# A change to a kernel

A Trainium2 kernel in raw Bass. Each change is traced through the code before it is run; then its result is given, and at the end why.

## The inputs

From the reference program:

~~~python
kernel_name = 'mk_decoder_postln_d2_seqx_r4_7ba8ce'
~~~

The reference program's inputs, by name, type and shape:

~~~text
x: float32 [4, 512, 256]
ctx_1024: float32 [4, 512, 256]
L0_attn_W_el: float32 [256, 24]
L0_attn_b_el: float32 [24]
L0_attn_W_le: float32 [24, 256]
L0_attn_b_le: float32 [256]
L0_xattn_Wq_c: float32 [256, 256]
L0_xattn_bq_c: float32 [256]
L0_xattn_Wk_s: float32 [256, 256]
L0_xattn_bk_s: float32 [256]
L0_xattn_Wv_s: float32 [256, 256]
L0_xattn_bv_s: float32 [256]
L0_xattn_Wq_s: float32 [256, 256]
L0_xattn_bq_s: float32 [256]
L0_xattn_Wk_c: float32 [256, 256]
L0_xattn_bk_c: float32 [256]
L0_xattn_Wv_c: float32 [256, 256]
L0_xattn_bv_c: float32 [256]
L0_xattn_Wg: float32 [256, 512]
L0_xattn_bg: float32 [256]
L0_ffn_combine_weights: float32 [2048, 8]
L0_ffn_top_idx: int32 [512, 8]
L0_ffn_W1: float32 [8, 256, 1024]
L0_ffn_b1: float32 [8, 1024]
L0_ffn_W2: float32 [8, 1024, 256]
L0_ffn_b2: float32 [8, 256]
L1_attn_Wq: float32 [256, 256]
L1_attn_bq: float32 [256]
L1_attn_Wk: float32 [256, 256]
L1_attn_bk: float32 [256]
L1_attn_Wv: float32 [256, 256]
L1_attn_bv: float32 [256]
L1_attn_Wo: float32 [256, 256]
L1_attn_bo: float32 [256]
L1_xattn_Wq: float32 [256, 1024]
L1_xattn_Wk: float32 [256, 1024]
L1_xattn_Wv: float32 [256, 1024]
L1_xattn_Wo: float32 [1024, 256]
L1_xattn_bo: float32 [256]
L1_ffn_gate_weight: float32 [32, 256]
L1_ffn_gate_up_proj: float32 [32, 384, 256]
L1_ffn_down_proj: float32 [32, 256, 192]
~~~

## The kernel

This version passes the check below. Parts that the changes do not touch are left out, as marked.

~~~python
from contextlib import ExitStack
import numpy as np
import concourse.bass as bass
from concourse import mybir
f32, f32r, bf16, i32 = mybir.dt.float32, mybir.dt.float32r, mybir.dt.bfloat16, mybir.dt.int32
ACT = mybir.ActivationFunctionType
ALU = mybir.AluOpType
AX = mybir.AxisListType
P = 128
B, S, D = 4, 512, 256
NT = B * S // P
TB = S // P
DC = D // P
EPS = 1e-5
E0, C0, F0 = 8, 512, 1024
FC0, CT0 = F0 // P, C0 // P
H1 = 16
E1, F1, CAP, TOPK = 32, 192, 256, 8
FH = F1 // 2
CT1 = CAP // P
GW = D + E0
FRACTAL = (2, 4, 8, 16, 32)
CREDIT = 1024
class Mark:
    def __init__(self, sem, k, section):
        self.sem, self.k, self.section = sem, k, section
class prev:
    def __init__(self, name):
        self.name = name
class Queue:
    def __init__(self, nc, ctx):
        self.nc, self.ctx = nc, ctx
        self.eng = {"pe": nc.tensor, "dve": nc.vector, "act": nc.scalar, "pool": nc.gpsimd, "sp": nc.sync}
        self.sems, self.base = {}, {}
        self.fence = ctx.enter_context(nc.semaphore("s_fence"))
        for e in ("pe", "dve", "act", "pool"):
            self._sem(e)
        self.section, self.ops, self.count, self.names, self.past = 0, [], {}, {}, {}
    def _sem(self, name, credit=CREDIT):
        if name not in self.sems:
            self.sems[name] = self.ctx.enter_context(self.nc.semaphore("s_" + name))
            self.base[name] = credit
            if credit:
                self.nc.sync.sem_inc(self.sems[name], credit)
    def _add(self, e, sem, by, fn, after, name, plain=False):
# ... lines 46 to 52 left out
        while rest:
# ... lines 54 to 56 left out
            else:
                flat.append(a)
        self.ops.append((e, sem, by, fn, [a for a in flat if a is not None], plain))
        return mark
    def op(self, e, fn, *after, name=None, inc=True, plain=False):
        return self._add(e, e if inc else None, 1, fn, after, name, plain)
    def dma(self, e, stream, fn, *after, name=None):
        self._sem(stream, 0 if e == "pool" else CREDIT)
        return self._add(e, stream, 16, fn, after, name, plain=e != "act")
    def _value(self, mark, n):
        base, per, times = self.past[mark.section]
        return base[mark.sem] + (times - 1) * per.get(mark.sem, 0) + mark.k
    def flush(self, n=None):
        ops, per, base = self.ops, self.count, dict(self.base)
        names, me, eng = self.names, self.section, self.eng
        outer, todo = {}, []
        for e, sem, by, fn, after, plain in ops:
            waits = []
            for a in after:
                lag = isinstance(a, prev)
                if lag and n is None:
                    continue
                a = names[a.name] if lag else a
                for mark in a if isinstance(a, list) else [a]:
                    if mark.section == me:
                        waits.append((mark.sem, mark.k - lag * per[mark.sem]))
                        assert base[mark.sem] + waits[-1][1] > 0, (mark.sem, mark.k)
                    else:
                        outer[e, mark.sem] = max(outer.get((e, mark.sem), 0), self._value(mark, n))
            todo.append((e, sem, by, fn, waits, plain))
        for (e, s), v in outer.items():
            eng[e].wait_ge(self.sems[s], v)
        def emit(i):
            at, seen = {}, {}
            for e, sem, by, fn, waits, plain in todo:
                need = {}
                for s, k in waits:
                    need[s] = max(k, need.get(s, k))
                for s in need if n is not None else ():
                    if (e, s) not in at:
                        at[e, s] = eng[e].snap(i * per[s] + base[s])
                for s, k in need.items():
                    if seen.get((e, s), -1 << 30) >= k:
                        continue
                    seen[e, s] = k
                    if n is None:
                        eng[e].wait_ge(self.sems[s], base[s] + k)
                    else:
                        eng[e].wait_ge(self.sems[s], at[e, s] + k)
                        if plain:
                            eng[e].sem_inc(self.fence, 1)
                ins = fn(i)
                if sem:
                    ins.then_inc(self.sems[sem], by)
        if n is None:
            emit(None)
        else:
            with self.nc.Fori(0, n) as i:
                emit(i)
        for s, c in per.items():
            self.base[s] += c * (n or 1)
        self.past[me] = (base, per, n or 1)
        self.section += 1
        self.ops, self.count, self.names = [], {}, {}
    def barrier(self):
        self.flush()
        for e in self.eng.values():
            for s, sem in self.sems.items():
                if self.base[s] not in (0, CREDIT):
                    e.wait_ge(sem, self.base[s])
def program(nc, T, out, phases=9, dbg=None):
    ctx = ExitStack()
    with ctx:
        ctx.enter_context(nc.allow_non_contiguous_dma(reason="broadcasts and small tables"))
        build(nc, ctx, T, out, phases)
def build(nc, ctx, T, out, phases):
    q = Queue(nc, ctx)
    V, A, PE, G, SP = nc.vector, nc.scalar, nc.tensor, nc.gpsimd, nc.sync
    used = {}
    def sb(name, shape, dt=f32, where=ctx):
        used[name] = used.get(name, 0) + 1
        if used[name] > 1:
            name += "_use%d" % used[name]
        return where.enter_context(nc.sbuf_tensor(name, shape, dt))[tuple(slice(None) for _ in shape)]
    bank = [ctx.enter_context(nc.psum_tensor(f"bank{k}", [P, 512], f32))[:, :] for k in range(8)]
    rows_d = nc.dram_tensor("rows_scratch", (B * S, GW), f32, kind="Internal").ap()
    acc_d = nc.dram_tensor("acc_scratch", (B * S, D), f32, kind="Internal").ap()
    hop_d = nc.dram_tensor("hop_scratch", (2, 2, DC, P, S), f32, kind="Internal").ap()
    slot_d = nc.dram_tensor("slot_scratch", (2, E1 * CAP), f32, kind="Internal").ap()
    X_all = sb("X", [P, TB + NT + TB, D])
    X = X_all[:, TB:TB + NT, :]
    ident = sb("ident", [P, P])
# ... lines 149 to 155 left out
    mhalf = sb("mhalf", [P, TB])
    load = q.dma("sp", "d_x", lambda i: SP.dma_start(X, T["x"].rearrange("(t p) d -> p t d", p=P)))
    load_id = q.dma("sp", "d_id", lambda i: SP.dma_start(ident, T["ident"]))
    c_half = q.op("pool", lambda i: G.memset(mhalf, -0.5))
    pad = q.op("pool", lambda i: G.memset(X_all[:, 0:TB, :], 0.0), c_half)
    q.op("pool", lambda i: G.memset(X_all[:, TB + NT:, :], 0.0), pad)
    def bank_free(k):
        return q.names.get("bank%d" % k) or prev("bank%d" % k)
    def bank_read(k, mark):
        q.names["bank%d" % k] = mark
    def batch_rows(i):
        return X[:, bass.ds(i * TB, TB), :]
    def take_batch(*after, pair=None):
        got = q.op("dve", lambda i: V.tensor_copy(xs, batch_rows(i)), *after, prev("summed_all"), prev("xs_read"))
        ready = []
        for c in range(DC):
            for t in range(TB):
                m = q.op("pe", lambda i, c=c, t=t: PE.transpose(bank[c][:, t * P:(t + 1) * P], xs[:, t, c * P:(c + 1) * P], ident),
                         got, bank_free(c), inc=t == TB - 1, name="xs_read")
            if pair is not None:
                ready.append(split(cut(pair, slice(None), c), bank[c], m, free=[prev("xT_read")], name="xT%d" % c))
                bank_read(c, ready[-1])
# ... lines 178 to 185 left out
    def norm_tile(t, ps, *after, extra=None, x_of=lambda i, t: xs[:, t, :]):
        a = q.op("dve", lambda i: V.tensor_tensor(summed[:, t, :], ps, x_of(i, t), ALU.add),
                 *after, prev("normed"), name="summed%d" % t)
        if extra is not None:
            a = q.op("dve", lambda i: V.tensor_tensor(summed[:, t, :], summed[:, t, :], extra, ALU.add), a)
        s = q.op("dve", lambda i: V.bn_stats(stats[:, t, :], summed[:, t, :]), a)
        return a, q.op("dve", lambda i: V.bn_aggr(mv[:, t, :], stats[:, t, :]), s, prev("veps"), name="summed_all", plain=True)
    def norm_batch(m, where):
        v = q.op("pool", lambda i: G.tensor_scalar(veps, mv[:, :, 1], EPS, None, ALU.add), m, name="veps", plain=True)
        r = q.op("pool", lambda i: G.tensor_tensor(rstd, veps, mhalf, ALU.pow), v, c_half)
        for t in range(TB):
            last = q.op("dve", lambda i, t=t: V.tensor_scalar(where(i, t), summed[:, t, :], mv[:, t, 0:1], rstd[:, t:t + 1],
                                                             ALU.subtract, ALU.mult), r, name="normed")
        return last
    def rows_of_next(i):
        return X_all[:, bass.ds(i * TB + 2 * TB, TB), :] if i is not None else X[:, 0:TB, :]
    def rows_before(i, t):
        return X_all[:, bass.ds(i * TB + t, 1), :].rearrange("p a d -> p (a d)") if i is not None else X[:, NT - TB + t, :]
    def to_X(i, t):
        return X[:, bass.ds(i * TB + t, 1), :].rearrange("p a d -> p (a d)")
    with ExitStack() as ph:
# ... lines 207 to 218 left out
        CW = sb("CW", [P, DC, 24], where=ph)
# ... lines 220 to 301 left out
    def parts(name, shape, where):
        return tuple(sb(name + x, shape, f32r, where=where) for x in ("_hi", "_lo"))
    def f32_of(ap):
        return ap.bitcast(f32)
    def split(pair, src, *after, free=(), e="act", name=None):
        if e == "act":
            a = q.op("act", lambda i: A.activation(pair[0], src, ACT.Copy), *after, *free)
        else:
            a = q.op("dve", lambda i: V.tensor_copy(pair[0], src), *after, *free)
        return q.op("dve", lambda i: V.tensor_tensor(pair[1], src, f32_of(pair[0]), ALU.subtract), a, *after, *free, name=name)
    def terms(lhs, rhs):
        return [(lhs[0], rhs[0]), (lhs[0], rhs[1]), (lhs[1], rhs[0])]
    def product(out, pairs, *after, name=None, first=True, last=True):
        seq = [t for p in pairs for t in terms(*p)]
        for n, (lhs, rhs) in enumerate(seq):
            m = q.op("pe", lambda i, lhs=lhs, rhs=rhs, n=n: PE.matmul(out, lhs, rhs, start=first and n == 0, stop=last and n == len(seq) - 1),
                     *after, inc=n == len(seq) - 1, name=name)
        return m
    def cut(pair, *idx):
        return tuple(p[idx] for p in pair)
    def weights_in(pair, stage, src, free, k=0):
        m = q.dma("sp", "d_stage%d" % k, lambda i: SP.dma_start(stage, src), free)
        return split(pair, stage, m, e="act")
    S_BANKS, T_BANKS, O_BANKS, M_BANK = (0, 1, 2), (3, 4), (5, 6), 7
    T_LAG, PV_LAG = 5, 6
    def attend(buf, scores, values, jobs, before=None, after=None):
# ... lines 328 to 381 left out
        def __init__(self, where, share=0):
            self.share = share
            self.P = [sb("P%d" % k, [P, TB, S], where=where) for k in range(2)]
            self.PT = [parts("PT%d" % k, [P, S], where) for k in range(3)]
            self.nmax = sb("nmax", [P, 8], where=where)
            self.rsum = sb("rsum", [P, 8], where=where)
            self.rinv = sb("rinv", [P, 8], where=where)
    def low_part(pair, full, name):
        q.op("dve", lambda i: V.tensor_tensor(pair[1], full, f32_of(pair[0]), ALU.subtract), q.names[name + "_hi"], name=name)
        q.names["full_read"] = q.names[name]
    def project(w, src, c, full, pair, bias, scale, ready, free, name, bk=M_BANK, low=True):
        m = product(bank[bk], [(cut(w, slice(None), k, slice(c * P, (c + 1) * P)), cut(src, slice(None), k)) for k in range(DC)],
                    ready, bank_free(bk), name=name + "_in")
        m = q.op("dve", lambda i: V.tensor_scalar(full, bank[bk], bias if bias is not None else 0.0, scale, ALU.add, ALU.mult), m,
                 q.names.get("full_read") or prev("full_read"))
        bank_read(bk, m)
        if not low:
            return q.op("act", lambda i: A.activation(pair[0], full, ACT.Copy), m, free, name=name + "_hi")
        m = split(pair, full, m, free=[free], name=name)
        q.names["full_read"] = m
        return m
    with ExitStack() as ph:
# ... lines 404 to 413 left out
        QK = [[parts("%s%d" % (n, d), [P, DC, S], ph) for n in ("QT", "KT")] for d in range(2)]
        VV = [parts("VV%d" % d, [P, TB, D], ph) for d in range(2)]
# ... lines 416 to 429 left out
        SC = D ** -0.5
# ... lines 431 to 444 left out
        def scores0(h, j):
            Q, K = QK[h]
            return [t for c in range(DC) for t in terms(cut(Q, slice(None), c, slice(j * P, (j + 1) * P)), cut(K, slice(None), c))], ready[h]
        def values0(h, kt):
            w = [ready["V", h, 0], ready["V", h, 1], ready["V", 1, 0], ready["V", 1, 1]]
            w += [bank_free(k) for k in O_BANKS] if kt == 0 else []
            return [(cut(VV[h], slice(None), kt, slice(c * P, (c + 1) * P)), O_BANKS[c], kt == 0, kt == TB - 1) for c in range(DC)], w
        def after0(h, m):
            for c in range(DC):
                r = q.op("act", lambda i, c=c: A.activation(cT[:, DC * h + c, :], bank[O_BANKS[c]], ACT.Identity, bias=bias0[:, 3 * h + 2, c:c + 1], scale=1.0),
                         m, prev("mixed"), name="bank%d" % O_BANKS[c])
                ready.setdefault(("out", h), []).append(r)
                ready.setdefault(("outp", h), []).append(split(cut(cTp, slice(None), DC * h + c), cT[:, DC * h + c, :], r, free=[prev("gate_in")]))
# ... lines 458 to 478 left out
        q.flush(B)
        q.barrier()
    if phases <= 2:
        return finish(q, out, X, SP)
    all_stats = sb("all_stats", [P, NT, 6])
    all_mv = sb("all_mv", [P, NT, 2])
    all_rstd = sb("all_rstd", [P, 2, NT])
    def norm_from_acc(result=None):
        quarter = [slice(k * TB, (k + 1) * TB) for k in range(B)]
        half_all = q.op("pool", lambda i: G.memset(all_rstd[:, 1, :], -0.5))
        for k in range(B):
            e, issuer = (("sp", SP), ("act", A))[k % 2]
            ld = q.dma(e, "d_acc%d" % k, lambda i, k=k, issuer=issuer: issuer.dma_start(X[:, quarter[k], :], acc_d.rearrange("(t p) d -> p t d", p=P)[:, quarter[k], :]))
            for t in range(NT)[quarter[k]]:
                q.op("dve", lambda i, t=t: V.bn_stats(all_stats[:, t, :], X[:, t, :]), ld, name="bn%d" % t)
            for t in range(NT)[quarter[k]]:
                m = q.op("dve", lambda i, t=t: V.bn_aggr(all_mv[:, t, :], all_stats[:, t, :]), q.names["bn%d" % t])
            m = q.op("pool", lambda i, k=k: G.tensor_scalar(all_rstd[:, 0, quarter[k]], all_mv[:, quarter[k], 1], EPS, None, ALU.add), m)
            q.op("pool", lambda i, k=k: G.tensor_tensor(all_rstd[:, 0, quarter[k]], all_rstd[:, 0, quarter[k]], all_rstd[:, 1, quarter[k]], ALU.pow), m, half_all, name="rstd%d" % k)
        for k in range(B):
            for t in range(NT)[quarter[k]]:
                m = q.op("dve", lambda i, t=t: V.tensor_scalar(X[:, t, :], X[:, t, :], all_mv[:, t, 0:1], all_rstd[:, 0, t:t + 1], ALU.subtract, ALU.mult), q.names["rstd%d" % k])
            if result is not None:
                e, issuer = (("sp", SP), ("act", A))[k % 2]
                q.dma(e, "d_out%d" % (k % 2), lambda i, k=k, issuer=issuer: issuer.dma_start(result.rearrange("(t p) d -> p t d", p=P)[:, quarter[k], :], X[:, quarter[k], :]), m)
        q.barrier()
    with ExitStack() as ph:
        W1 = [sb("W1_%d" % b, [P, DC, F0], where=ph) for b in range(2)]
        W2 = [sb("W2_%d" % b, [P, FC0, D], where=ph) for b in range(2)]
        b1 = sb("b1", [P, E0 * FC0], where=ph)
        b2 = sb("b2", [P, E0 * D], where=ph)
        idx_all = sb("idx_all", [P, (E0 + 2) * CT0], i32, where=ph)
        tok_col = sb("tok_col", [P, E0 * CT0], where=ph)
        tok_row = sb("tok_row", [P, E0 * C0], i32, where=ph)
        lower = sb("lower", [P, P], where=ph)
        idx = [sb("idx%d" % b, [P, CT0], i32, where=ph) for b in range(2)]
        rows = [sb("rows%d" % b, [P, CT0, GW], where=ph) for b in range(2)]
        wcol = [sb("wcol%d" % b, [P, CT0], where=ph) for b in range(2)]
        GT = [sb("GT%d" % b, [P, DC, C0], where=ph) for b in range(2)]
        hT = [sb("hT%d" % b, [P, FC0, C0], where=ph) for b in range(2)]
        same = [sb("same%d" % b, [P, CT0, P], where=ph) for b in range(2)]
        junk = sb("junk", [P, P], where=ph)
        again = sb("again", [P, 2 * CT0], where=ph)
        sidx = [sb("sidx%d" % b, [P, CT0], i32, where=ph) for b in range(2)]
        wv = [sb("wv%d" % b, [P, D], where=ph) for b in range(2)]
        merged = [sb("merged%d" % b, [P, CT0, D], where=ph) for b in range(2)]
        for dst, src in ((b1, T["b1"]), (b2, bass.AP(T["b2"].tensor, 0, [[0, P], [1, E0 * D]])), (lower, T["lower"])):
            w_in = q.dma("act", "d_w0", lambda i, dst=dst, src=src: A.dma_start(dst, src))
        i_in = q.dma("pool", "d_g0", lambda i: G.dma_start(idx_all[:, 0:E0 * CT0], T["idx"]))
        padded = [i_in, q.op("pool", lambda i: G.memset(idx_all[:, E0 * CT0:], 0))]
        j_in = q.dma("pool", "d_g1", lambda i: G.dma_start(tok_row, bass.AP(T["tok"].tensor, 0, [[0, P], [1, E0 * C0]])))
        rows_in = [q.dma("sp", "d_rows", lambda i: SP.dma_start(rows_d[:, D:GW], T["combine"])),
                   q.dma("pool", "d_sc1", lambda i: G.dma_start(rows_d.rearrange("(t p) d -> p t d", p=P)[:, :, 0:D], X))]
        acc_in = q.dma("pool", "d_sc0", lambda i: G.dma_start(acc_d.rearrange("(t p) d -> p t d", p=P), X))
        tok_f = q.op("dve", lambda i: V.tensor_copy(tok_col, idx_all[:, 0:E0 * CT0]), i_in)
        q.flush()
        def gather0(i, b, rows_free):
            m = q.op("pool", lambda _, b=b, i=i: G.tensor_copy(idx[b], idx_all[:, i(_, b)]), padded, rows_free, q.names.get("gathered%d" % b))
            for t in range(CT0):
                q.dma("pool", "d_g%d" % b, lambda _, b=b, t=t: G.indirect_dma_start(rows[b][:, t, :], None, rows_d, bass.IndirectOffsetOnAxis(ap=idx[b][:, t:t + 1], axis=0)),
                      m, rows_in, rows_free, name="gathered%d" % b)
        for b in range(2):
            gather0(lambda _, b: slice(b * CT0, (b + 1) * CT0), b, None)
        q.flush()
        for b in range(2):
            for dst, name in ((W1[b], "W1"), (W2[b], "W2")):
                w = q.dma("sp", "d_e%d" % b, lambda i, b=b, dst=dst, name=name: SP.dma_start(dst, T[name][bass.ds(2 * i + b, 1)].rearrange("a p c f -> p (a c) f")), prev("W_read%d" % b))
            g = prev("gathered%d" % b)
            for c in range(DC):
                for t in range(CT0):
                    m = q.op("pe", lambda i, b=b, t=t, c=c: PE.transpose(bank[c][:, t * P:(t + 1) * P], rows[b][:, t, c * P:(c + 1) * P], ident),
                             g, (q.names["GT%d" % c] if b else prev("GT%d" % c)), inc=t == CT0 - 1)
                m_t = m
# ... lines 552 to 558 left out
            for t in range(CT0):
                a = q.op("dve", lambda i, b=b, t=t: V.tensor_scalar(same[b][:, t, :], tok_row[:, bass.ds((2 * i + b) * C0 + t * P, P)], tok_col[:, bass.ds((2 * i + b) * CT0 + t, 1)], None, ALU.is_equal),
                         tok_f, j_in, prev("same_read%d" % b))
                m = q.op("dve", lambda i, b=b, t=t: V.scalar_tensor_tensor(junk, tok_row[:, bass.ds((2 * i + b) * C0 + t * P, P)], tok_col[:, bass.ds((2 * i + b) * CT0 + t, 1)], lower,
                                                                        ALU.is_equal, ALU.mult, accum_out=again[:, t:t + 1]), w_in, q.names.get("junk") or prev("junk"), name="junk")
            m = q.op("dve", lambda i: V.tensor_scalar(again[:, CT0:2 * CT0], again[:, 0:CT0], 0.0, float(1 << 16), ALU.is_gt, ALU.mult), m)
# ... lines 565 to 572 left out
            for t in range(CT0):
# ... lines 574 to 585 left out
                a = q.op("dve", lambda i, b=b, t=t, bm=bm: V.tensor_copy(merged[b][:, t, :], bank[bm][:, 0:D]), m3, prev("stored%d" % b), name="mg%d" % (t % 2))
                q.dma("pool", "d_sc%d" % b, lambda i, b=b, t=t: G.indirect_dma_start(acc_d, bass.IndirectOffsetOnAxis(ap=sidx[b][:, t:t + 1], axis=0), merged[b][:, t, :], None,
                                                                           compute_op=ALU.add, bounds_check=B * S - 1, oob_is_err=False),
                      a, found, acc_in, q.names.get("stored") or prev("stored"), name="stored")
            q.names["stored%d" % b] = q.names["stored"]
        q.flush(E0 // 2)
        q.barrier()
    norm_from_acc()
    if phases <= 3:
        return finish(q, out, X, SP)
    MAX_BANKS, ST_BANKS, OUT_BANKS, ROW_BANK, SPARE_BANK = (0, 1), (2, 3), (4, 5), 6, 7
    OUT_LAG = 9
    ROWS = 96
    MAX_ROW = 64
    STEPS = TB * H1
    def at(name):
        return q.names.get(name) or prev(name)
    def attend_heads(lags, buf, maxima, row, scores, values, after, events, loop=True):
        ROW_LAG, ST_LAG, OUT_LAG = lags
        def group(bk, pairs, *after, name):
            for n, (lhs, rhs) in enumerate(pairs):
                m = q.op("pe", lambda i, lhs=lhs, rhs=rhs, n=n: PE.matmul(bank[bk], lhs, rhs, start=n == 0, stop=n == len(pairs) - 1),
                         *after, inc=n == len(pairs) - 1, name=name)
            return m
        def now(s, lag):
            u = s - lag
            return u if loop and u >= 0 else u + STEPS if u < 0 else None
        for s in range(STEPS if loop else STEPS // 2):
# ... lines 614 to 622 left out
            if u is not None:
# ... lines 624 to 628 left out
                PT = buf.PT[u % len(buf.PT)]
# ... lines 630 to 660 left out
            for T_, of_next, f in events:
                if (T_ % STEPS == s) if loop else (T_ - STEPS == s and not of_next):
                    f()
    class HeadBuffers:
        def __init__(self, where, n, n_parts=0):
            self.PT = [sb("ST%d" % k, [P, S], where=where) for k in range(n)]
            self.PTp = [parts("STp%d" % k, [P, S], where) for k in range(n_parts)]
            self.nmax = sb("nmax1", [P, 2 * TB], where=where)
            for ap in (*self.PT, self.nmax, *(f32_of(x) for p in self.PTp for x in p)):
                q.op("dve", lambda i, ap=ap: V.memset(ap, 1.0))
        def open_sum(self, values, out_lag):
            h, kt = divmod(STEPS - out_lag, TB)
            lhs, bk, first, last, ready = values(h, kt)
            rhs = self.PTp[0][0] if self.PTp else self.PT[0]
            q.op("pe", lambda i: PE.matmul(bank[bk], rhs[:, 0:P], rhs, start=True, stop=False))
    def out_base(t, bo, row):
        q.op("dve", lambda i: V.tensor_tensor(summed[:, t, :], row(i, t), bo, ALU.add), at("normed%d" % t), name="summed%d" % t)
    def out_products(attT, Wo, ready, tiles, chunks, name):
        for t in tiles:
            half = bank[SPARE_BANK][:, (t % 2) * D:(t % 2 + 1) * D]
            for g in chunks:
                q.op("pe", lambda i, t=t, g=g, half=half: PE.matmul(half, attT[:, g, t * P:(t + 1) * P], Wo[:, g, :], start=g == chunks[0], stop=g == chunks[-1]),
                     ready, bank_free(SPARE_BANK), inc=g == chunks[-1], name=name)
        for t in tiles:
            q.names["out%d" % t] = q.names[name]
    def out_sum(t):
        half = bank[SPARE_BANK][:, (t % 2) * D:(t % 2 + 1) * D]
        q.op("dve", lambda i: V.tensor_tensor(summed[:, t, :], half, summed[:, t, :], ALU.add), at("out%d" % t), at("summed%d" % t), name="bank%d" % SPARE_BANK)
        q.names["summed%d" % t] = q.names["bank%d" % SPARE_BANK]
    def out_stats(t):
        s_ = q.op("dve", lambda i: V.bn_stats(stats[:, t, :], summed[:, t, :]), at("summed%d" % t))
        q.names["to_aggregate%d" % t] = s_
    def out_mean(t):
        q.op("dve", lambda i: V.bn_aggr(mv[:, t, :], stats[:, t, :]), at("to_aggregate%d" % t), at("veps"), at("normed%d" % (TB - 1)), name="mv", plain=True)
    def out_rstd():
        v = q.op("pool", lambda i: G.tensor_scalar(veps, mv[:, :, 1], EPS, None, ALU.add), at("mv"), [at("normed%d" % t) for t in range(TB)], name="veps", plain=True)
        q.op("pool", lambda i: G.tensor_tensor(rstd, veps, mhalf, ALU.pow), v, name="rstd")
    def out_norm(t):
        q.op("dve", lambda i: V.tensor_scalar(rows_before(i, t), summed[:, t, :], mv[:, t, 0:1], rstd[:, t:t + 1], ALU.subtract, ALU.mult), at("rstd"), name="normed%d" % t)
    def norm_events(T_):
        return [*((T_ + t, lambda t=t: out_stats(t)) for t in range(TB)), *((T_ + t + 1, lambda t=t: out_mean(t)) for t in range(TB)),
                (T_ + TB + 1, out_rstd), *((T_ + TB + 3 + t, lambda t=t: out_norm(t)) for t in range(TB))]
    with ExitStack() as ph:
        LAGS = (4, 7, 9)
        DONE = STEPS - 1 + LAGS[2]
        HD, HG = D // H1, 2
        BLOCK, ONE, LO = P // HG, HD, 2 * HD
# ... lines 708 to 721 left out
        Vone = sb("Vone", [P, TB, H1, P], f32r, where=ph)
        gathered_o = [sb("gathered_o%d" % k, [P, S], where=ph) for k in range(2)]
        sums = sb("sums", [P, TB, HG], where=ph)
        att = sb("att", [P, TB, D], where=ph)
        attT = turned
        for dst, src in ((Wo, T["Wo1"]), (bqkv, T["bqkv"]), (cs, T["cs"]), (bo, bass.AP(T["bo1"].tensor, 0, [[0, P], [1, D]])),
                         (bv, bass.AP(T["bv1"].tensor, 0, [[0, P], [1, D]]))):
            w_in = q.dma("act", "d_w0", lambda i, dst=dst, src=src: A.dma_start(dst, src))
        z = None
        for r in (rows_q, rows_k):
            z = q.op("pool", lambda i, r=r: G.memset(f32_of(r[MAX_ROW:ROWS]), 0.0), z)
        z = q.op("pool", lambda i: G.memset(f32_of(rows_k[MAX_ROW:MAX_ROW + 1]), 1.0), z)
        z = q.op("dve", lambda i: V.memset(f32_of(Vone), 0.0))
        def head_columns(g, n, k):
            return bass.AP(Vone.tensor, Vone.offset + g * HG * P + n, [Vone.ap[0], [H1 * P, TB], [P + BLOCK, HG], [1, k]])
        for g in range(H1 // HG):
            z = q.op("dve", lambda i, g=g: V.memset(f32_of(head_columns(g, ONE, 1)), 1.0), z)
        w_done = []
        for k, (t, n) in enumerate(((Wq, "Wq1"), (Wk, "Wk1"), (Wv, "Wv1"))):
            w_done.append(weights_in(t, stage[k % 2], T[n], w_done[0] if k == 2 else None, k % 2))
        q.barrier()
        Vc = sb("Vc", [P, TB, D], where=ph)
        prep = {}
        def take():
            prep["xs"] = q.op("dve", lambda i: V.tensor_copy(xs, rows_of_next(i)), prev("xs_read"), prev("turned0"), prev("turned1"))
        def turn(c):
            for t in range(TB):
                m = q.op("pe", lambda i, c=c, t=t: PE.transpose(bank[SPARE_BANK][:, t * P:(t + 1) * P], xs[:, t, c * P:(c + 1) * P], ident),
                         prep["xs"], bank_free(SPARE_BANK), inc=t == TB - 1, name="xs_read")
            prep["xT", c] = q.op("act", lambda i, c=c: A.activation(xT[:, c, :], bank[SPARE_BANK], ACT.Copy), m, prev("xT_read"), name="bank%d" % SPARE_BANK)
        def rope(c):
            x_in = [prep["xT", 0], prep["xT", 1]]
            b = q.op("pool", lambda i, c=c: G.tensor_tensor(part[:, c, :], xT[:, 1, :], cs[:, 1 - c, :], ALU.mult), x_in, q.names["xs_read"], prev("turned%d" % c), plain=True)
            a = q.op("dve", lambda i, c=c: V.tensor_tensor(turned[:, c, :], xT[:, 0, :], cs[:, c, :], ALU.mult), x_in, prev("turned_read%d" % c), at("att_read"))
            prep["mul", c] = a, b
            q.names["xT_read"] = [a, b] + (list(prep["mul", 0]) if c else [])
        def rope_end(c):
            m = q.op("dve", lambda i, c=c: V.tensor_tensor(turned[:, c, :], turned[:, c, :], part[:, c, :], ALU.add if c else ALU.subtract), *prep["mul", c], name="turned%d" % c)
            prep["src", c] = split(cut(srcp, slice(None), c), turned[:, c, :], m, free=[prev("src_read")], name="turned_read%d" % c)
        def to_stack(n, g):
            w, scale = ((Wq, HD ** -0.5), (Wk, 1.0))[n]
            project(w, srcp, g, full, cut(qkp, slice(None), g), bqkv[:, n, g:g + 1], scale, [prep["src", 0], prep["src", 1]], [at("hopped0"), at("hopped1")], "qk%d%d" % (n, g), bk=SPARE_BANK, low=False)
        def to_stack_low(n, g):
            low_part(cut(qkp, slice(None), g), full, "qk%d%d" % (n, g))
        def hop_out(n):
            for p in range(2):
                q.dma("sp", "d_hop%d" % n, lambda i, p=p: SP.dma_start(hop_d[n, p].rearrange("g r s -> r g s"), f32_of(qkp[p])),
                      q.names["qk%d0" % n], q.names["qk%d1" % n], at("rows_in0"), at("rows_in1"), name="hopped%d" % n)
        def stack_in(half):
            hs = slice(half * H1 // 2, (half + 1) * H1 // 2)
            stream = "d_stack%d" % half
            after = [at("second%d" % h) for h in range(H1)[hs]]
            q.dma("pool", stream, lambda i: G.dma_start(rows_q[MAX_ROW:MAX_ROW + 1, hs], T["zeros"]), after)
            for n, (dst, order) in enumerate(((rows_q, (0, 1, 0, 1)), (rows_k, (0, 0, 1, 1)))):
                for k, p in enumerate(order):
                    q.dma("pool", stream, lambda i, n=n, k=k, p=p, dst=dst: G.dma_start(dst[k * 16:(k + 1) * 16, hs], hop_d[n, p, half].rearrange("(h f) s -> f h s", f=16)),
                          at("hopped0"), at("hopped1"), after, name="rows_in%d" % half)
        def v_in(t):
            m = product(bank[SPARE_BANK][:, 0:D], [(cut(srcp, slice(None), c, slice(t * P, (t + 1) * P)), cut(Wv, slice(None), c)) for c in range(DC)],
                        prep["src", 0], prep["src", 1], bank_free(SPARE_BANK), name="src_read")
            q.names["Vc"] = q.op("dve", lambda i, t=t: V.tensor_tensor(Vc[:, t, :], bank[SPARE_BANK][:, 0:D], bv, ALU.add), m, [at("Vone%d" % g) for g in range(H1 // HG)], name="bank%d" % SPARE_BANK)
        def v_place(g):
            last = (g + 1) * HG * TB - 1
            hi, lo = head_columns(g, 0, HD), head_columns(g, LO, HD)
            src = Vc[:, :, g * HG * HD:(g + 1) * HG * HD].rearrange("p t (k f) -> p t k f", k=HG)
            a = q.op("dve", lambda i: V.tensor_copy(hi, src), at("Vc"), at("pv%d" % last))
            q.op("dve", lambda i: V.tensor_tensor(lo, src, f32_of(hi), ALU.subtract), a, name="Vone%d" % g)
        prepare = [(16, take), (18, lambda: turn(0)), (19, lambda: turn(1)), (21, lambda: rope(0)), (22, lambda: rope(1)), (24, lambda: rope_end(0)), (25, lambda: rope_end(1)),
                   (28, lambda: to_stack(0, 0)), (31, lambda: to_stack(0, 1)), *((T_ + 2, lambda n=n, g=g: to_stack_low(n, g)) for T_, n, g in ((28, 0, 0), (31, 0, 1), (34, 1, 0), (37, 1, 1))), (33, lambda: hop_out(0)), (34, lambda: to_stack(1, 0)), (37, lambda: to_stack(1, 1)), (39, lambda: hop_out(1)),
                   *((40 + 2 * t, lambda t=t: v_in(t)) for t in range(TB)),
                   (47, lambda: stack_in(0)), (STEPS + LAGS[1], lambda: stack_in(1)),
                   *((max(48 + g, (g + 1) * HG * TB + LAGS[2]), lambda g=g: v_place(g)) for g in range(H1 // HG))]
        for T_, f in sorted(prepare, key=lambda e: e[0]):
            f()
        q.barrier()
        def maxima_r(h, j):
            return [(rows_q[:, h, j * P:(j + 1) * P], rows_k[:, h, :])], at("rows_in%d" % (h // 8))
        def row_r(h):
            return rows_q[MAX_ROW:MAX_ROW + 1, h, :]
        def scores_r(h, kt):
            return [(rows_k[:, h, kt * P:(kt + 1) * P], rows_q[:, h, :])]
        def values_r(h, kt):
            g, k = divmod(h, HG)
            return Vone[:, kt, h, :], OUT_BANKS[g % 2], k == 0 and kt == 0, k == HG - 1 and kt == TB - 1, at("Vone%d" % g)
        def after_r(h, m):
            g, k = divmod(h, HG)
            if k == HG - 1:
                bk = OUT_BANKS[g % 2]
                q.op("act", lambda i: A.activation(gathered_o[g % 2], bank[bk], ACT.Copy), m, at("gathered_read%d" % (g % 2)), name="bank%d" % bk)
                q.names["gathered_o%d" % g] = q.names["bank%d" % bk]
        def over_sums(g):
            for t in range(TB):
                m = q.op("pe", lambda i, t=t: PE.transpose(bank[SPARE_BANK][:, t * P:(t + 1) * P], gathered_o[g % 2][:, t * P:(t + 1) * P], ident), at("gathered_o%d" % g), bank_free(SPARE_BANK), inc=t == TB - 1,
                         name="gathered_read%d" % (g % 2))
            o = bank[SPARE_BANK].rearrange("p (t k x) -> p t k x", t=TB, k=HG)
            cols = att[:, :, g * HG * HD:(g + 1) * HG * HD].rearrange("p t (k f) -> p t k f", k=HG)
            r = q.op("dve", lambda i: V.reciprocal(sums, o[:, :, :, ONE]), m, at("att"))
            m = q.op("dve", lambda i: V.tensor_copy(cols, o[:, :, :, LO:LO + HD]), m, at("att_T"))
            m = q.op("dve", lambda i: V.tensor_tensor(cols, o[:, :, :, 0:HD], cols, ALU.add), m, name="bank%d" % SPARE_BANK)
            q.op("dve", lambda i: V.tensor_tensor(cols, cols, bass.AP(sums.tensor, sums.offset, [*sums.ap, [0, HD]]), ALU.mult), r, m, name="att")
        def att_turn(c):
            for t in range(TB):
                m = q.op("pe", lambda i, c=c, t=t: PE.transpose(bank[SPARE_BANK][:, t * P:(t + 1) * P], att[:, t, c * P:(c + 1) * P], ident),
                         at("att"), bank_free(SPARE_BANK), inc=t == TB - 1, name="att_T")
            q.op("act", lambda i: A.activation(attT[:, c, :], bank[SPARE_BANK], ACT.Copy), m, at("att_read"), at("turned_read%d" % c), name="bank%d" % SPARE_BANK)
            q.names["attT%d" % c] = q.names["bank%d" % SPARE_BANK]
        def outs(tiles):
            out_products(attT, Wo, [at("attT0"), at("attT1")], tiles, range(DC), "att_read")
        finish_r = [*((((g + 1) * HG * TB + LAGS[2] + 2), lambda g=g: over_sums(g)) for g in range(H1 // HG)),
                    (DONE + 4, lambda: att_turn(0)), (DONE + 5, lambda: att_turn(1)), *((DONE + 3 + t, lambda t=t: out_base(t, bo, rows_before)) for t in range(TB)),
                    (DONE + 7, lambda: outs((0, 1))), (DONE + 8, lambda: out_sum(0)), (DONE + 8, lambda: out_sum(1)), (DONE + 8, lambda: outs((2, 3))),
                    (DONE + 9, lambda: out_sum(2)), (DONE + 9, lambda: out_sum(3)), *norm_events(DONE + 10)]
        events = [(T_, True, f) for T_, f in prepare] + [(T_, False, f) for T_, f in finish_r]
        clear = [q.op("dve", lambda i, ap=ap: V.memset(ap, 0.0)) for ap in (*gathered_o, att, attT)]
        q.barrier()
        buf.open_sum(values_r, LAGS[2])
        q.barrier()
        attend_heads(LAGS, buf, maxima_r, row_r, scores_r, values_r, after_r, events)
        q.flush(B)
        q.barrier()
        attend_heads(LAGS, buf, maxima_r, row_r, scores_r, values_r, after_r, events, loop=False)
        q.flush()
        q.barrier()
    if phases <= 4:
        return finish(q, out, X, SP)
    with ExitStack() as ph:
        HD, N, NG = 64, 512, H1 // 2
        SLOTS = 4
        DONE = STEPS - 1 + OUT_LAG
        buf = HeadBuffers(ph, 4)
        Wq, Wk, Wv = (parts("W" + n, [P, DC, H1 * HD], ph) for n in "qkv")
        Wo = sb("Wo", [P, NG, D], where=ph)
        bo = sb("bo", [P, D], where=ph)
        srcp = parts("srcp", [P, DC, S], ph)
        ctxp = parts("ctxp", [P, DC, S], ph)
# ... lines 857 to 861 left out
        Vone = sb("Vone", [P, TB, NG, 3 * HD], where=ph)
        attT = sb("attT", [P, NG, S], where=ph)
        sums, rinv = (sb(n, [P, S], where=ph) for n in ("sums", "rinv"))
        for dst, src in ((Wo, T["Wo2"]), (bo, bass.AP(T["bo2"].tensor, 0, [[0, P], [1, D]]))):
            w_in = q.dma("act", "d_w0", lambda i, dst=dst, src=src: A.dma_start(dst, src))
        z = None
# ... lines 868 to 872 left out
        for k in (2, 3):
            for ap in (qs[k], ks[k], q2[k][0:MAX_ROW], k2[k][0:MAX_ROW]):
                q.op("dve", lambda i, ap=ap: V.memset(f32_of(ap), 0.0))
        stage = attT.rearrange("p g s -> p (g s)").rearrange("p (k c n) -> p k c n", k=2, c=DC)
        w_done = []
        for k, (t, n) in enumerate(((Wq, "Wq2"), (Wk, "Wk2"), (Wv, "Wv2"))):
            w_done.append(weights_in(t, stage[:, k % 2], T[n], w_done[0] if k == 2 else None, k % 2))
        q.barrier()
        prep = {}
        def ctx_of_next(i):
            return (T["ctxT"][bass.ds(i + 1, 1)] if i is not None else T["ctxT"][0:1]).rearrange("a p c s -> p (a c) s")
        def fetch():
            prep["xs"] = q.op("dve", lambda i: V.tensor_copy(xs, rows_of_next(i)), prev("xs_read"))
            prep["ctx"] = q.dma("sp", "d_ctx", lambda i: SP.dma_start(ctxT, ctx_of_next(i)), prev("ctx_read"))
        def ctx_in():
            prep["k"] = split(ctxp, ctxT, prep["ctx"], free=[q.names.get("ctxp_read")], name="ctx_read")
        def turn(c):
            for t in range(TB):
                m = q.op("pe", lambda i, c=c, t=t: PE.transpose(bank[SPARE_BANK][:, t * P:(t + 1) * P], xs[:, t, c * P:(c + 1) * P], ident),
                         prep["xs"], bank_free(SPARE_BANK), inc=t == TB - 1, name="xs_read")
            prep["q", c] = split(cut(srcp, slice(None), c), bank[SPARE_BANK], m, free=[q.names.get("srcp_read")], name="bank%d" % SPARE_BANK)
        def pair_product(g, of):
            if of == "q":
                w, src, bk, r = Wq, srcp, SPARE_BANK, [prep.get(("q", 0)), prep.get(("q", 1))]
            else:
                w, src, bk, r = Wk, ctxp, ROW_BANK, prep.get("k")
            prep[of, "ps"] = product(bank[bk], [(cut(w, slice(None), c, slice(g * P, (g + 1) * P)), cut(src, slice(None), c)) for c in range(DC)],
                                     r, bank_free(bk), name={"q": "srcp_read", "k": "ctxp_read"}[of])
# ... lines 901 to 913 left out
        def v_in(t, n, bk=SPARE_BANK):
            m = product(bank[bk], [(cut(ctxp, slice(None), c, slice(t * P, (t + 1) * P)), cut(Wv, slice(None), c, slice(n * N, (n + 1) * N))) for c in range(DC)],
                        bank_free(bk), name="ctxp_read")
            dst = bass.AP(Vone.tensor, Vone.offset + (t * NG + n * NG // 2) * 3 * HD, [Vone.ap[0], [3 * HD, NG // 2], [2 * HD, 2], [1, HD]])
            src = bank[bk].rearrange("p (g k f) -> p g k f", g=NG // 2, k=2)
            q.op("act", lambda i: A.activation(dst, src, ACT.Copy), m, at("pv%d" % ((n + 1) * STEPS // 2 - 1)), name="bank%d" % bk)
            q.names["V%d_%d" % (n, t)] = q.names["bank%d" % bk]
# ... lines 921 to 937 left out
        def operands_of(h):
            return [at("q_of%d" % h), at("k_of%d" % h)]
        def maxima_x(h, j):
            z = h % SLOTS
            return [(qs[z][:, j * P:(j + 1) * P], ks[z])], operands_of(h)
        def row_x(h):
            return q2[h % SLOTS][MAX_ROW:MAX_ROW + 1, :]
        def scores_x(h, kt):
            z = h % SLOTS
            return [(ks[z][:, kt * P:(kt + 1) * P], qs[z]), (k2[z][:, kt * P:(kt + 1) * P], q2[z])]
        def values_x(h, kt):
            return Vone[:, kt, h // 2, (h % 2) * HD:(h % 2) * HD + P], OUT_BANKS[h % 2], kt == 0, kt == TB - 1, at("V%d_%d" % (h // 8, kt))
        def after_x(h, m):
            o, s_ = (slice(0, HD), slice(HD, P)) if h % 2 == 0 else (slice(HD, P), slice(0, HD))
            ps = bank[OUT_BANKS[h % 2]]
            q.op("act", lambda i: A.activation(sums[o], ps[s_], ACT.Copy), m, at("rinv"), name="sums%d" % h)
            q.op("act", lambda i: A.activation(attT[o, h // 2, :], ps[o], ACT.Copy), m, at("att_read%d" % (h // 8)), name="bank%d" % OUT_BANKS[h % 2])
            q.names["raw%d" % h] = q.names["bank%d" % OUT_BANKS[h % 2]]
        def invert(g, t):
            cols = slice(t * P, (t + 1) * P)
            q.op("dve", lambda i: V.reciprocal(rinv[:, cols], sums[:, cols]), at("sums%d" % (2 * g)), at("sums%d" % (2 * g + 1)), at("att%d" % ((g - 1) % NG)), name="rinv")
        def over_sums(g):
            q.op("dve", lambda i: V.tensor_tensor(attT[:, g, :], attT[:, g, :], rinv, ALU.mult), at("rinv"), at("raw%d" % (2 * g)), at("raw%d" % (2 * g + 1)), name="att%d" % g)
        def outs(tiles, n):
            out_products(attT, Wo, [at("att%d" % g) for g in range(NG // 2 * n, NG // 2 * (n + 1))], tiles, range(NG // 2 * n, NG // 2 * (n + 1)), "att_read%d" % n)
        def out_steps(T_, n):
            return [(T_, lambda: outs((0, 1), n)), (T_ + 1, lambda: out_sum(0)), (T_ + 1, lambda: out_sum(1)), (T_ + 1, lambda: outs((2, 3), n)),
                    (T_ + 2, lambda: out_sum(2)), (T_ + 2, lambda: out_sum(3))]
# ... lines 966 to 985 left out
    with ExitStack() as ph:
# ... lines 987 to 989 left out
        with ExitStack() as route:
            TE = [P, NT, E1]
            gw = sb("gw", [P, DC, E1], where=route)
            L = sb("L", TE, where=route)
# ... lines 994 to 1010 left out
            A_ = [sb("A%d" % b, [P, NT, 8, 16], where=route) for b in range(2)]
            B_ = [sb("B%d" % b, [P, NT, 8, 16], where=route) for b in range(2)]
            BV = [sb("BV%d" % b, [P, NT, 2, 128], where=route) for b in range(2)]
# ... lines 1014 to 1032 left out
            def every(ap, n):
                return bass.AP(ap.tensor, ap.offset, [*ap.ap, [0, n]])
# ... lines 1035 to 1065 left out
                def along(ap):
                    return bass.AP(ap.tensor, ap.offset, [ap.ap[0], [0, NT], [0, 8], [1, 16]])
                def per_tile(ap):
                    return bass.AP(ap.tensor, ap.offset, [*ap.ap, [0, 8], [0, 16]])
                def value(v, z=z):
                    ap = BV[z][:, :, v, :]
                    return ap.rearrange("p t (e j) -> p t e j", j=16)
# ... lines 1073 to 1081 left out
                def agree(g=g, z=z, n=n):
                    ps = bank[1 + z][:, 0:256].rearrange("p (v x) -> p v x", v=2).rearrange("p v (e j) -> p v e j", j=16)
                    on = bass.AP(diag.tensor, diag.offset, [diag.ap[0], [0, 2], [1, 8], [0, 16]])
                    n = q.op("dve", lambda i, ps=ps, on=on: V.tensor_tensor(cross, ps, on, ALU.mult), n, free.get("cross"))
                    free["bank", z] = n
                    n = q.op("dve", lambda i, g=g: V.tensor_reduce(slots[:, g, :, :], cross.rearrange("p v e j -> p v j e"), AX.X, ALU.add), n)
                    free["cross"] = n
                    for v in range(2):
                        d = q.dma("sp", "d_slot", lambda i, g=g, v=v: SP.dma_start(slot_d[v, g * 2048:(g + 1) * 2048].rearrange("(p j) -> p j", j=16), slots[:, g, v, :]), n)
                    return d
# ... lines 1092 to 1110 left out
        RT = [sb("RT%d" % b, [P, DC, CAP], where=ph) for b in range(2)]
# ... lines 1112 to 1114 left out
        def gather1(i, b, rows_free):
            m = q.op("pool", lambda _, b=b, i=i: G.tensor_copy(gidx[b], gidx_all[:, i(_, b)]), rows_free, q.names.get("gathered%d" % b))
            for t in range(CT1):
                q.dma("pool", "d_g%d" % b, lambda _, b=b, t=t: G.indirect_dma_start(rows1[b][:, t, :], None, rows_d, bass.IndirectOffsetOnAxis(ap=gidx[b][:, t:t + 1], axis=0)),
                      m, rows_free, name="gathered%d" % b)
# ... lines 1120 to 1125 left out
        def turn_rows(b):
            for c in range(DC):
                for t in range(CT1):
                    m = q.op("pe", lambda i, b=b, t=t, c=c: PE.transpose(bank[b][:, c * CAP + t * P:c * CAP + (t + 1) * P], rows1[b][:, t, c * P:(c + 1) * P], ident),
                             prev("gathered%d" % b), prev("RT%d" % b), inc=t == CT1 - 1)
            gather1(lambda i, b: bass.ds((2 * i + b + 2) * CT1, CT1), b, m)
            q.op("act", lambda i: A.activation(RT[b].rearrange("p c s -> p (c s)"), bank[b], ACT.Copy), m, prev("RT_read%d" % b), name="RT%d" % b)
        def hidden(b):
            for half in range(2):
                for f in range(2):
                    for c in range(DC):
                        m = q.op("pe", lambda i, half=half, f=f, c=c: PE.matmul(bank[2 + 2 * b + half][0:FH, f * CAP:(f + 1) * CAP],
                                                                        Wgu[b][:, c, half * F1 + f * FH:half * F1 + (f + 1) * FH], RT[b][:, c, :], start=c == 0, stop=c == DC - 1),
                                 w_of[b], q.names["RT%d" % b], prev("act1_%d" % b) if half == 0 else prev("h1_%d" % b), inc=c == DC - 1, name="RT_read%d" % b)
                if half == 0:
                    s_ = q.op("act", lambda i: A.activation(act1[b].rearrange("p c s -> p (c s)"), bank[2 + 2 * b][0:FH, :], ACT.Silu), m, prev("h1_%d" % b), name="act1_%d" % b)
            q.op("dve", lambda i: V.tensor_tensor(h1[b].rearrange("p c s -> p (c s)"), bank[3 + 2 * b][0:FH, :], act1[b].rearrange("p c s -> p (c s)"), ALU.mult), m, s_, prev("h_read%d" % b), name="h1_%d" % b)
# ... lines 1143 to 1163 left out
    norm_from_acc(out)
def finish(q, out, X, SP):
    q.dma("sp", "d_out", lambda i: SP.dma_start(out.rearrange("(t p) d -> p t d", p=P), X))
    q.barrier()
# ... lines 1168 to 1207 left out
def chunks(w):
    return w.reshape(w.shape[0] // P, P, *w.shape[1:]).swapaxes(0, 1)
# ... lines 1210 to 1225 left out
    tok = w[g + "top_idx"].T
# ... lines 1227 to 1244 left out
def kernel(**inputs):
    from concourse import bacc
    from concourse.bass_utils import run_bass_kernel_spmd
    arrays = layout(**{k: np.asarray(v) for k, v in inputs.items()})
    nc = bacc.Bacc("TRN2", target_bir_lowering=False, num_devices=1)
    T = {k: nc.dram_tensor("in_" + k, v.shape, mybir.dt.from_np(v.dtype), kind="ExternalInput").ap() for k, v in arrays.items()}
    out = nc.dram_tensor("out_0", (B * S, D), f32, kind="ExternalOutput").ap()
    program(nc, T, out)
    r = run_bass_kernel_spmd(nc, [{"in_" + k: v for k, v in arrays.items()}], core_ids=[0])
    return r.results[0]["out_0"].reshape(B, S, D)
~~~

## The check

Each version is built for the chip and then run in the instruction-level simulator with its race detector on. The run must end, and the outputs must be finite and agree with the reference within bounds. A version can fail by a data race, a semaphore race, a deadlock, NaN or inf, wrong values, a read of memory that it has not written, or a refusal by the build. The simulator fills memory that was never written with NaN and refuses most reads of bytes that still belong to an earlier tile.

## Change 1, to the kernel above

~~~diff
--- before.py
+++ after.py
@@ -118,11 +118,11 @@
         self.past[me] = (base, per, n or 1)
         self.section += 1
         self.ops, self.count, self.names = [], {}, {}
-    def barrier(self):
+    def barrier(self, but=()):
         self.flush()
         for e in self.eng.values():
             for s, sem in self.sems.items():
-                if self.base[s] not in (0, CREDIT):
+                if self.base[s] not in (0, CREDIT) and s not in but:
                     e.wait_ge(sem, self.base[s])
 def program(nc, T, out, phases=9, dbg=None):
     ctx = ExitStack()
@@ -526,10 +526,12 @@
             w_in = q.dma("act", "d_w0", lambda i, dst=dst, src=src: A.dma_start(dst, src))
         i_in = q.dma("pool", "d_g0", lambda i: G.dma_start(idx_all[:, 0:E0 * CT0], T["idx"]))
         padded = [i_in, q.op("pool", lambda i: G.memset(idx_all[:, E0 * CT0:], 0))]
+        rows_of_tiles = rows_d.rearrange("(t p) d -> p t d", p=P)[:, :, 0:D]
+        rows_in = [q.dma("sp", "d_rows0", lambda i: SP.dma_start(rows_of_tiles[:, 0:NT // 2], X[:, 0:NT // 2])),
+                   q.dma("act", "d_rows1", lambda i: A.dma_start(rows_of_tiles[:, NT // 2:], X[:, NT // 2:])),
+                   q.dma("pool", "d_sc1", lambda i: G.dma_start(rows_d[:, D:GW], T["combine"]))]
+        acc_in = q.dma("pool", "d_sc0", lambda i: G.dma_start(acc_d.rearrange("(t p) d -> p t d", p=P), X))
         j_in = q.dma("pool", "d_g1", lambda i: G.dma_start(tok_row, bass.AP(T["tok"].tensor, 0, [[0, P], [1, E0 * C0]])))
-        rows_in = [q.dma("sp", "d_rows", lambda i: SP.dma_start(rows_d[:, D:GW], T["combine"])),
-                   q.dma("pool", "d_sc1", lambda i: G.dma_start(rows_d.rearrange("(t p) d -> p t d", p=P)[:, :, 0:D], X))]
-        acc_in = q.dma("pool", "d_sc0", lambda i: G.dma_start(acc_d.rearrange("(t p) d -> p t d", p=P), X))
         tok_f = q.op("dve", lambda i: V.tensor_copy(tok_col, idx_all[:, 0:E0 * CT0]), i_in)
         q.flush()
         def gather0(i, b, rows_free):
@@ -737,6 +739,8 @@
         for g in range(H1 // HG):
             z = q.op("dve", lambda i, g=g: V.memset(f32_of(head_columns(g, ONE, 1)), 1.0), z)
         w_done = []
+        for ap in (*gathered_o, att):
+            q.op("dve", lambda i, ap=ap: V.memset(ap, 0.0))
         for k, (t, n) in enumerate(((Wq, "Wq1"), (Wk, "Wk1"), (Wv, "Wv1"))):
             w_done.append(weights_in(t, stage[k % 2], T[n], w_done[0] if k == 2 else None, k % 2))
         q.barrier()
@@ -793,7 +797,6 @@
                    *((max(48 + g, (g + 1) * HG * TB + LAGS[2]), lambda g=g: v_place(g)) for g in range(H1 // HG))]
         for T_, f in sorted(prepare, key=lambda e: e[0]):
             f()
-        q.barrier()
         def maxima_r(h, j):
             return [(rows_q[:, h, j * P:(j + 1) * P], rows_k[:, h, :])], at("rows_in%d" % (h // 8))
         def row_r(h):
@@ -832,10 +835,8 @@
                     (DONE + 7, lambda: outs((0, 1))), (DONE + 8, lambda: out_sum(0)), (DONE + 8, lambda: out_sum(1)), (DONE + 8, lambda: outs((2, 3))),
                     (DONE + 9, lambda: out_sum(2)), (DONE + 9, lambda: out_sum(3)), *norm_events(DONE + 10)]
         events = [(T_, True, f) for T_, f in prepare] + [(T_, False, f) for T_, f in finish_r]
-        clear = [q.op("dve", lambda i, ap=ap: V.memset(ap, 0.0)) for ap in (*gathered_o, att, attT)]
-        q.barrier()
         buf.open_sum(values_r, LAGS[2])
-        q.barrier()
+        q.barrier(but=("d_stack1",))
         attend_heads(LAGS, buf, maxima_r, row_r, scores_r, values_r, after_r, events)
         q.flush(B)
         q.barrier()
~~~

### Trace

1. The hunks, in order.
 - `barrier(but=())`: can now leave named semaphores out of its waits.
 - MoE prologue: the X columns of `rows_d` move to SP `d_rows0` and ACT `d_rows1`, `combine` moves to Pool `d_sc1`, and `acc_in` is queued before `j_in`.
 - Attention set-up: memsets of `gathered_o` and `att` are added before the first barrier.
 - The barrier after the prologue run of `prepare` is removed.
 - The `clear` memsets (`gathered_o`, `att`, `attT`) and their barrier are removed. The last barrier becomes `barrier(but=("d_stack1",))`.

2. MoE loads. Do the new copies cover `rows_d`? `NT` is 16, so the halves are tiles 0..7 and 8..15, columns 0..255. `combine` fills columns 256..263. The three destinations are disjoint and together complete. X was finished before the preceding `q.barrier()`. Each gather lists `rows_in`, now three marks from an older section, so `outer` makes Pool wait for the full `d_rows0`, `d_rows1` and `d_sc1`. X is next written in `norm_from_acc`, after a barrier with no exclusion. Those waits close the question.

3. Semaphores of that hunk. `d_rows0` and `d_rows1` are created with credit 1024 and each gets one increment of 16, so the target is 1040. The Pool streams have credit 0. `d_sc1` still gets one DMA before the loop and `d_g1` still gets `j_in`. `acc_in` stays in the scatter's wait list. Plain copies without cast are legal on SP and ACT. Nothing here stalls.

4. Moved memsets. Could something overwrite `gathered_o` or `att` before the loop? `stage` is used in this section, but its definition is among the lines left out ahead of the allocation of `gathered_o` and `att`, so it cannot be a view of them. The printed prologue functions `take`, `turn`, `rope`, `rope_end`, `to_stack`, `to_stack_low`, `hop_out`, `stack_in`, `v_in` and `v_place` never write either. The zeros survive, and the set-up barrier waits for DVE.

5. `attT` is no longer cleared. It is `turned`. `rope(0)` and `rope(1)` write both chunks in the prologue. In loop trip 0, `DONE` is 63+9=72, so `att_turn` runs at events 76 and 77, which are steps 12 and 13, while `outs` first reads at event 79, step 15. `attT` is rewritten before that read, so the clear was not needed.

6. `open_sum` now shares a section with `prepare`. `divmod(64-9, 4)` gives h=13, kt=3, so g=6 and the bank is `OUT_BANKS[0]` = 4. Printed prologue work uses only bank 7. Its operand comes from `buf`, whose memset to 1.0 is emitted in the constructor. The `buf` line itself is left out, but it lies ahead of the set-up barrier. There is no PSUM conflict.

7. The excluded semaphore. The prologue runs every entry of `prepare`, including `(STEPS + LAGS[1], lambda: stack_in(1))`. That issues one DMA of zeros to `rows_q[64:65, 8:16]` and eight DMAs from `hop_d` into partitions 0..63 of `rows_q[:, 8:16]` and `rows_k[:, 8:16]`, all on `d_stack1`: nine increments of 16, value 144. Before the change two later barriers made every engine wait for 144. Now none waits for it, since the sole remaining barrier skips that name. Which loop instruction is the first to wait on `d_stack1`?

8. Loop waits on it. `maxima_r(h, j)` asks for `rows_in%d` of h//8. If it is taken at its own step, which the left-out lines would show, h=8 comes at step 32. `hop_out(0)` asks at step 33. By then the name is set by `stack_in(1)` of the loop (71 % 64 = step 7), so the wait is base 144 plus 144 in trip 0, and it covers both sets. That protects heads 8..15 of the current batch from step 32 on. It says nothing for steps 0..31.

9. Early steps of trip 0. `now(s, lag)` in loop mode wraps: with lag 7, s=0 gives u=57, h=14, kt=1; s=2 gives u=59, h=14, kt=3; s=6 gives u=63, h=15, kt=3. `scores_r(14, 1)` reads `rows_k[:, 14, 128:256]` and `rows_q[:, 14, :]`, which the prologue `stack_in(1)` writes. It returns operands and no mark. In later trips PE has already passed the step-32 wait of the previous trip, so these wrapped reads are covered. In trip 0 only the barrier covered them. The call site inside `attend_heads` is left out, so its additional waits cannot be quoted; a `prev` wait on a semaphore other than `d_stack1` would already be satisfied at trip 0.

10. The same hole between writes. At step 7 of trip 0, `stack_in(1)` runs again and writes the same bytes as the prologue's nine DMAs. Its printed waits are `second8`..`second15`, `hopped0` and `hopped1`. `hopped` names DMAs on `d_hop0` and `d_hop1`, not `d_stack1`. Both sets are on the Pool queue, but the Trainium skill's DMA page says two DMAs through the same engine or queue are not ordered, only the completion semaphore orders them. Nothing printed makes Pool wait for 144 before reissuing. This is a write-after-write pair on `rows_q` and `rows_k`, independent of how the score matmul is emitted, unless an unseen `second` operation descends from a `d_stack1` wait.

11. Could the data work already be ordered by time? After `stack_in(1)` the prologue still has `v_place` on DVE for g=7, and the barrier waits for DVE. That may give the DMAs time to land, but no edge ties DVE's increments to `d_stack1`. If they land late, partitions 0..63 of head 14 may not yet have been written through `rows_q` and `rows_k`, a secondary form of the fault. The counts on `d_stack1` stay consistent, since every later wait needs the whole sum; there is no deadlock or ambiguous wait.

12. Weighing. The MoE reorder, the moved memsets and the merged sections close. The open place is the exclusion of `d_stack1`: wrapped score reads of heads 14 and 15 in trip 0, and the rewrite at step 7, have no printed order after the prologue's DMAs. A read of bytes not yet written depends on timing; the missing order exists on every schedule. The forecast is a data race on `rows_q`/`rows_k`, with the reservation that the waits inside `attend_heads` are partly unseen.

Verdict before the run: it fails with a data race (chance of passing: 14 in 100).

### Result

The version failed with a semaphore race.

~~~text
SemaphoreRace: DVE (I-1644) waits for semaphore $117 s_d_g1 >= 16, which can be met by Pool (I-1599) (incremented it to 16) and also by Pool (I-1634) (incremented it to 80): on hardware the wait may pass after either.
~~~

## Trying a fix

The message has DVE waiting for `s_d_g1 >= 16`, the mark `j_in`. Pool raises the count to 16 with `j_in`, then four `gather0` DMAs of b=1 reach 16+64=80. The change queues `j_in` behind the `d_sc1` copy; `rows_in` no longer places it before the gathers, so their early increments can fill the count before `tok_row` lands. Pool can wait for `j_in` before gathering; an explicit wait keeps the new order and needs no ring argument. The same slip, a completion nobody waits for, stands in `barrier(but=("d_stack1",))`: at step 7 of trip 0 `stack_in(1)` rewrites bytes of the prologue's nine DMAs without a printed wait, and wrapped score reads likely race too. That exclusion must go.

~~~diff
--- before.py
+++ after.py
@@ -536,5 +536,5 @@
         q.flush()
         def gather0(i, b, rows_free):
-            m = q.op("pool", lambda _, b=b, i=i: G.tensor_copy(idx[b], idx_all[:, i(_, b)]), padded, rows_free, q.names.get("gathered%d" % b))
+            m = q.op("pool", lambda _, b=b, i=i: G.tensor_copy(idx[b], idx_all[:, i(_, b)]), padded, j_in, rows_free, q.names.get("gathered%d" % b))
             for t in range(CT0):
                 q.dma("pool", "d_g%d" % b, lambda _, b=b, t=t: G.indirect_dma_start(rows[b][:, t, :], None, rows_d, bass.IndirectOffsetOnAxis(ap=idx[b][:, t:t + 1], axis=0)),
@@ -837,5 +837,5 @@
         events = [(T_, True, f) for T_, f in prepare] + [(T_, False, f) for T_, f in finish_r]
         buf.open_sum(values_r, LAGS[2])
-        q.barrier(but=("d_stack1",))
+        q.barrier()
         attend_heads(LAGS, buf, maxima_r, row_r, scores_r, values_r, after_r, events)
         q.flush(B)
~~~

`flush` emits Pool's wait for `d_g1 >= 16` before the first gathers, so every increment toward 80 follows `j_in`; the later waits for 16 then stay safe. No count changes and `j_in` needs nothing from the gathers, so no cycle arises. The full barrier covers 144 on `d_stack1` before the loop. What remains is a fault in left-out lines: an alias of the early memsets, the place of `buf`, or another use of the new stream names. These look less likely than a pass. Chance of passing: 85 in 100.

The patched version passed the check.

The run confirms that the patched version passes the check; it was not run on a chip. The wait on `j_in` cures the fault the message names. It gives up the overlap of the `tok_row` load with the gathers, b=0 included, though those use `d_g0`. The `q.barrier()` hunk drops the `d_stack1` exclusion and leaves `but` unused. No run tested it alone, so "must go" is argued, not proven. The words "a completion nobody waits for" are too strong: DVE does wait for `j_in`, and by trace step 8 `hop_out(0)` waits at step 33 for a `d_stack1` count that covers the prologue's DMAs. What the message shows missing is an order before the next increments of `d_g1`; for `d_stack1` the wait that is not printed is one before step 7 writes the same bytes.

## Why change 1 failed

A wait for one DMA's count is safe against a later increment on the same semaphore when that increment is ordered after the wait, or after the increments that the wait counted. In change 1 the `gather0` increments of b=1 on `d_g1` were ordered after neither.

The passing kernel queued `j_in` before the Pool `d_sc1` DMA. By the Trainium skill's DMA page, SWDGE posts from all 16 engines, each increment landing after that engine's earlier writes. A full `d_sc1`, which every gather awaited through `rows_in`, therefore implied a complete `j_in`. On a chip the wait could pass before `j_in` is complete (not run).

The trace in hindsight. Step 3 stopped short: "`d_g1` still gets `j_in`" and "Nothing here stalls" are both true, but they cover only totals and stalls, not whether the wait for 16 can be met by another DMA. Step 1 had noted that `acc_in` now precedes `j_in`, but no step asked what the old order gave. Listing the users of "d_g1" beside the gather's wait list `m, rows_in, rows_free` would have exposed the missing edge. Step 2 examined those same waits only for the `rows_d` data. Step 12's "The MoE reorder, the moved memsets and the merged sections close" is therefore false for the reorder.

Step 7 miscounts the barriers: before the change three, not two, followed the prologue's `stack_in(1)` (after `prepare`, after `clear` and after `open_sum`). The `d_stack1` hole that the trace ranked first is not what the message names, and no run shows it. The patched version does not have it, because its last barrier again waits for every used semaphore.

To carry over. When a DMA is moved and its semaphore is also raised by others, check for each wait on it that every increment it did not count is ordered after the wait, or after the increments that it counted. The second order can come from a direct wait for the moved DMA, or from a wait for the full completion of a later DMA on the same SWDGE queue.
